# Transformer block with adaptive norms, rotary causal attention and routed low-rank experts

A Trainium2 kernel in Tile, and a series of changes to it. Each change is traced through the code, then its result is given.

`open_up` first projects token block 0 by hand: TensorE accumulates values, keys and queries into six PSUM banks, taken as the two halves of three `sc` tiles, in two passes over the contraction. The remaining blocks, the modulation rows and most output products are generator items whose pieces are issued by `fill`, in `open_up` and between the steps of causal attention. `plan_order` searches a model of the engines for that issue order, and the main loop then emits maxima, scores, weighted sums, denominators and filler pieces letter by letter. ScalarE and VectorE evacuate PSUM and, with GpSimd, apply norms, rotation and softmax parts, and `Stream` objects feed weight and token tiles by DMA from the sync queue. The framework's dependency tracking and pool slots order writers and readers, and the slot counts (`sc` 3, `et` 4, `w` 5, `x` 4, `q` 12) bound how far work runs ahead.

## The inputs

The reference program's inputs, by name, type and shape:

~~~text
L0_attn_x: float32 [1, 2048, 1024]
L0_attn_Wq: float32 [1024, 1024]
L0_attn_Wk: float32 [1024, 256]
L0_attn_Wv: float32 [1024, 256]
L0_attn_Wo: float32 [1024, 1024]
L0_ffn_route_w: float32 [8, 1024]
L0_ffn_A: float32 [8, 16, 1024]
L0_ffn_Bw: float32 [8, 1024, 16]
L0_c: float32 [1, 1024]
L0_wmod: float32 [1024, 6144]
~~~

## The kernel

This version passes the check below. Parts that the changes do not touch are left out, as marked.

~~~python
import collections
import math
from contextlib import ExitStack
import concourse.bass as bass
import concourse.tile as tile
from concourse import mybir
from concourse.masks import make_identity
from concourse._compat import with_exitstack
F32 = mybir.dt.float32
BF16 = mybir.dt.bfloat16
AF = mybir.ActivationFunctionType
ALU = mybir.AluOpType
AX = mybir.AxisListType
PSUM = bass.MemoryType.PSUM
P = 128
T = 2048
D = 1024
NC = D // P
HD = 32
NG = 8
E, R = 8, 16
ER = E * R
QB = 512
NQB = T // QB
TB = 256
EPS = 1e-5
MASKED = -3.0e38
ROPE_BASE = 500000.0
NW = 5
NX = 4
LEAD = 3
# ... lines 32 to 35 left out
FLIP = (("act", 0.9), ("dve", 0.8))
TURN = (("dve", 1.4), ("pool", 2.6))
PAIRED = 4
NORM = ("stats", "root", "step", "apply")
KINDS = {
# ... lines 41 to 51 left out
TAIL = (
# ... lines 53 to 55 left out
PRE = tuple(k for k in NORM for _ in range(2)) + ("mark",)
TO_ENGINE, TO_PE, BETWEEN = 0.25, 0.2, 0.15
class Plan:
    FIELDS = (
# ... lines 60 to 66 left out
ENGINE = {"dve": Plan.DVE, "act": Plan.ACT, "pool": Plan.POOL}
def plan_order(parts, trail, steps, ahead, starts, tiles, ends, rates, gates):
# ... lines 69 to 103 left out
    def start(s, form, ready):
        old = s[FORM]
        if form == "R":
            price = 0.225 if old != "R" else 0.03
        elif form == "C":
            price = 0.14 if old == "R" else 0.16 if old == "W" else 0.03
        else:
            price = 0.22 if old == "R" else 0.16 if old == "C" else 0.06
        s[FORM] = form
        at = s[PE] + price
        return ready if ready > at else at
    def use(s, engine, us, after):
        t = s[engine]
        t = (after if after > t else t) + us
        s[engine] = t
        return t + 0.09
    def read(s, at):
        s[T0], s[T1], s[T2] = s[T1], s[T2], at + TO_PE
    def free_et(s, at, n):
        s[ETS] = s[ETS] + (at + BETWEEN,) * n
    def flush(s):
        while s[LATER]:
            divide(s)
    def divide(s):
        s[LATER] -= 1
        if s[LATER]:
            done = use(s, DVE, 0.83, s[RD] + BETWEEN)
        else:
            s[DIVIDED] = use(s, POOL, 1.27, s[DVE] + 0.09 + BETWEEN)
        s[PATH] = ("V", s[PATH])
# ... lines 134 to 152 left out
    def rows(s):
        n = s[ROWS]
        s[PE] = start(s, "C", max(s[T0], s[MINUS][n])) + 0.3
        s[WORK] += 0.3
        done = use(s, ACT, 0.5, s[PE] + TO_ENGINE)
        read(s, done)
        s[MINUS] = s[MINUS][:n] + (done + TO_PE,) + s[MINUS][n + 1 :]
        s[ROWS] += 1
# ... lines 161 to 178 left out
    def et_ready(s, i):
        return s[READY][i - s[SCORED] + 4]
# ... lines 181 to 198 left out
    def shares(s):
        flush(s)
        n = s[SHARED]
        ready = max(s[T0], s[ACC] + TO_PE, et_ready(s, ends[n] - 1) + TO_PE)
        s[PE] = start(s, "C", ready) + 0.00167 * (QB + 384)
        s[WORK] += 0.00167 * (QB + 384)
        s[ACC_FREE] = s[PE] + TO_ENGINE
        free_et(s, s[PE], 2)
        s[RD] = use(s, ACT, 0.5, s[PE] + TO_ENGINE)
        read(s, s[RD])
        s[LATER] = 5
        s[SHARED] += 1
# ... lines 211 to 238 left out
    def evict(s, who):
        done, after = 0.0, s[PE] + TO_ENGINE
        for e, us in who:
            if e == "pool":
                use(s, POOL, us, done + BETWEEN)
            else:
                done = max(done, use(s, ENGINE[e], us, after))
        return done
# ... lines 247 to 262 left out
    def choices(s):
# ... lines 264 to 266 left out
        if m < len(ahead):
            n = ahead[m][0]
            if s[FILL] >= unit_needs[m][0] and not (m == final[n] and s[ROWS] < n):
                if m - due[s[SCORED]] < 3:
                    found.append((free2, "M", maxima))
        if s[SCORED] < len(tiles):
            n, kc = tiles[s[SCORED]]
            if n < s[ROWS] and s[SCORED] - s[SUMMED] < 2 and not (s[SHARED] < n and kc > 1):
                found.append((max(free2, s[MINUS][n] - 0.8), "S", scores))
        if s[SUMMED] < s[SCORED]:
            n, kc = tiles[s[SUMMED]]
            if not (s[SHARED] < n and kc == 1) and s[FILL] >= sums_need[s[SUMMED] > 0]:
                found.append((et_ready(s, s[SUMMED]) + TO_PE, "P", sums))
        if s[SHARED] < last_step and s[SUMMED] >= ends[s[SHARED]]:
# ... lines 281 to 284 left out
        behind = s[SCORED] == len(tiles)
        if s[TRAIL] < s[KNOWN] and KINDS[trail[s[TRAIL]]][0] and not s[OPEN]:
            found.append((max(s[BANK], s[PART] + TO_PE), "T", follow))
        i = s[FILL]
        if i < len(parts):
            p = parts[i]
            if (
                p.when <= s[NOW] and need[i] <= s[TRAIL] and at[i][2] <= s[TOKENS]
                and len(s[COME]) >= at[i][0]
                and (s[CREDIT] > -3.0 or behind or s[OPEN])
            ):
                found.append((0.0 if s[OPEN] else s[BANK], "F", other))
        return found
    final = {n: m for m, (n, _, _) in enumerate(ahead)}
    due = []
    for n, kc in tiles:
        span = starts[n + 2] - starts[n + 1] if n < last_step else 0.0
        due.append(starts[n + 1] + span * (kc + LEAD) / (4 * (steps[n][0] + 1)))
    due.append(len(ahead))
    s = [0.0] * len(Plan.FIELDS)
    s[FORM], s[OPEN] = "C", False
    for f in (MAXIMA, SCORED, SUMMED, ROWS, SHARED, FILL, TRAIL, LATER):
        s[f] = 0
    s[KNOWN] = known
    s[ETS] = (0.0,) * 4
    s[MINUS] = ()
    s[READY] = (0.0,) * 4
    s[COME] = (0.0,) * NW
    s[CREDIT] = gates["credit"]
    s[TURNED] = gates["turned"]
    s[DVE], s[POOL], s[T2] = gates["busy"]
    s[NOW] = 0
    s[TOKENS] = gates["tokens"]
    s[PATH] = None
    WIDTH, GRAIN = 200, 0.4
    PACE_OTHER, PACE_MAXIMA = 0.3, 1.0
    waiting = {0: [s]}
    key = 0
    top = 0
    best = None
    while key <= top:
        states = waiting.pop(key, ())
        key += 1
        if not states:
            continue
        kept = {}
        for s in states:
# ... lines 332 to 335 left out
            mark = (s[MAXIMA], s[SCORED], s[SUMMED], s[ROWS], s[SHARED], s[FILL], s[TRAIL], s[FORM])
            if mark not in kept or lost < kept[mark][0]:
                kept[mark] = (lost, s)
        for _, s in sorted(kept.values(), key=lambda k: k[0])[:WIDTH]:
            if s[SUMMED] == len(tiles) and s[FILL] == len(parts) and s[TRAIL] == len(trail):
                if best is None or s[PE] < best[PE]:
                    best = s
                continue
# ... lines 344 to 346 left out
            while (
                s[TRAIL] < s[KNOWN] and not KINDS[trail[s[TRAIL]]][0] and s[PART] <= s[PE]
                and tokens_for.get(s[TRAIL], 0) <= s[TOKENS]
            ):
                s = list(s)
                follow(s)
            found = choices(s)
            if not found:
                if s[TRAIL] < s[KNOWN] and not KINDS[trail[s[TRAIL]]][0]:
                    s = list(s)
                    s[PE] = max(s[PE], s[PART])
                    k = max(key - 1, int(s[WORK] / GRAIN))
                    waiting.setdefault(k if k >= key else key, []).append(s)
                    top = max(top, key)
                continue
            soon = min(f[0] for f in found)
            soon = max(soon, s[PE])
            for ready, letter, act in found:
                if ready > soon + 1.5:
                    continue
                new = list(s)
                if letter == "D" or letter == "S" and tiles[new[SCORED]][1] == 0:
                    flush(new)
                if letter != "T":
                    new[PATH] = (letter, new[PATH])
                act(new)
                k = max(key, int(new[WORK] / GRAIN))
                waiting.setdefault(k, []).append(new)
                if k > top:
                    top = k
    order = []
    path = best[PATH]
    while path:
# ... lines 380 to 399 left out
):
    nc = tc.nc
    ctx.enter_context(tc.manual_schedule())
    const = ctx.enter_context(tc.tile_pool(name="const", bufs=1))
    wpool = ctx.enter_context(tc.tile_pool(name="wpool", bufs=NW))
    xpool = ctx.enter_context(tc.tile_pool(name="xpool", bufs=NX))
    qpool = ctx.enter_context(tc.tile_pool(name="qpool", bufs=12))
    one = ctx.enter_context(tc.tile_pool(name="one", bufs=1))
    two = ctx.enter_context(tc.tile_pool(name="two", bufs=2))
    tiny = ctx.enter_context(tc.tile_pool(name="tiny", bufs=4))
    epool = ctx.enter_context(tc.tile_pool(name="epool", bufs=4))
    ps_s = ctx.enter_context(tc.tile_pool(name="ps_s", bufs=3, space=PSUM))
    ps_o = ctx.enter_context(tc.tile_pool(name="ps_o", bufs=1, space=PSUM))
    ps_f = ctx.enter_context(tc.tile_pool(name="ps_f", bufs=1, space=PSUM))
    c_sb = const.tile([P, NC], F32, name="c_sb")
    nc.sync.dma_start(c_sb, c)
    ident = const.tile([P, P], F32, name="ident")
    make_identity(nc, ident)
    silu_c = const.tile([P, NC], F32, name="silu_c")
# ... lines 419 to 425 left out
    silu_p = const.tile([P, NC, HD], F32, name="silu_p")
    nc.gpsimd.memset(silu_p, 0.0)
    nc.vector.tensor_copy(silu_p[:, :, 0], silu_c)
    ones_p = const.tile([P, P], F32, name="ones_p")
    nc.gpsimd.memset(ones_p, 1.0)
    causal = const.tile([P, 1, P], F32, name="causal")
# ... lines 432 to 436 left out
    ramp = const.tile([P, E], F32, name="ramp")
    for e in range(E):
        nc.gpsimd.memset(ramp[:, e : e + 1], float(E - e))
    ident_h = const.tile([P, P], BF16, name="ident_h")
    nc.vector.tensor_copy(ident_h, ident)
    ones_h = const.tile([P, P], BF16, name="ones_h")
    nc.gpsimd.memset(ones_h, 1.0)
    pick = const.tile([P, 4, P], BF16, name="pick")
    later = const.tile([P, 4, P], BF16, name="later")
# ... lines 446 to 454 left out
    nb = const.tile([P, 4, 4, HD], BF16, name="nb")
    nc.gpsimd.memset(nb, 0.0)
    nts = []
    for i in range(2):
        nt = const.tile([P, QB], BF16, tag=f"nt{i}", name=f"nt{i}")
        nc.gpsimd.memset(nt, 0.0)
        nts.append(nt)
    sign = const.tile([P, 1], F32, name="sign")
    rot_sb = two.tile([P, 512], F32, tag="half", name="rot_sb", bufs=3)[:, :P]
# ... lines 464 to 466 left out
    ar_sb = const.tile([P, NC, ER + E], F32, name="ar_sb")
    bw_sb = const.tile([P, D], F32, name="bw_sb")
    gate = const.tile([P, D], F32, name="gate")
    mod_cols = {i: const.tile([P, NC], F32, tag=f"mod{i}", name=f"mod{i}") for i in (0, 1, 3, 4)}
    k_t = const.tile([P, 2, T], F32, name="k_t")
    v_sb = const.tile([P, T // P, NG, HD], F32, name="v_sb")
    q_t = {}
    class Stream:
        def __init__(self, pool, tag, depth):
            self.pool, self.tag, self.depth = pool, tag, depth
            self.loads, self.tiles = [], []
            self.freed = self.used = 0
        def pump(self, most=1 << 30):
            while len(self.tiles) < min(len(self.loads), self.freed + self.depth, most):
                n = len(self.tiles)
                shape, load = self.loads[n]
                t = self.pool.tile(shape, F32, tag=self.tag, name=f"{self.tag}_{n}")
                load(t)
                self.tiles.append(t)
        def take(self, n=1):
            got = self.tiles[self.used : self.used + n]
            assert len(got) == n
            self.used += n
            return got
        def loaded(self):
            return self.used < len(self.tiles)
        def free(self, n=1):
            self.freed += n
            self.pump()
    weights = Stream(wpool, "w", NW)
    tokens = Stream(xpool, "x", NX)
    def want_wmod(i, half):
        for kp in range(NC // 2):
            col = i * D + half * 512
            src = wmod[kp * 2 * P : (kp + 1) * 2 * P, col : col + 512].rearrange(
                "(k p) n -> p k n", p=P
            )
            weights.loads.append(([P, 2, 512], lambda t, s=src: nc.sync.dma_start(t, s)))
    resident = {}
    def load_values_keys(kh):
        rows = slice(kh * 512, (kh + 1) * 512)
        t = epool.tile([P, 4, QB], F32, tag="et", name=f"vk_{kh}")
        for i, w in enumerate((wv, wk)):
            nc.sync.dma_start(
                t[:, :, i * TB : (i + 1) * TB], w[rows, :].rearrange("(k p) n -> p k n", p=P)
            )
        resident["vk", kh] = t
    def load_queries(kh, half):
        for kp in (2 * kh, 2 * kh + 1):
            t = qpool.tile([P, 2, QB], F32, tag="q", name=f"wq_{half}_{kp}")
            nc.sync.dma_start(
                t,
                wq[kp * 2 * P : (kp + 1) * 2 * P, half * 512 : (half + 1) * 512].rearrange(
                    "(k p) n -> p k n", p=P
                ),
            )
            resident["q", half, kp] = t
    def want_qkv():
        for w in (wv, wk):
            for kq in range(2):
                src = w[kq * 512 : (kq + 1) * 512, :].rearrange("(k p) n -> p k n", p=P)
                weights.loads.append(([P, 4, 256], lambda t, s=src: nc.sync.dma_start(t, s)))
        for half in range(2):
            for kp in range(4):
                src = wq[kp * 2 * P : (kp + 1) * 2 * P, half * 512 : (half + 1) * 512].rearrange(
                    "(k p) n -> p k n", p=P
                )
                weights.loads.append(([P, 2, 512], lambda t, s=src: nc.sync.dma_start(t, s)))
    wo_quads = wo.rearrange("(a j h d) n -> a h j d n", a=2, j=4, h=4, d=HD)
    def want_wo(pairs):
        for nh in range(2):
            for mp in pairs:
                def load(t, nh=nh, mp=mp):
                    for i in range(2):
                        m = 2 * mp + i
                        nc.sync.dma_start(
                            t[:, i, :], wo_quads[m // 4, m % 4][:, :, nh * 512 : (nh + 1) * 512]
                        )
                weights.loads.append(([P, 2, 512], load))
    def want_token(t):
        tokens.loads.append(
            ([P, D], lambda s, t=t: nc.sync.dma_start(s, x[t * P : (t + 1) * P, :]))
        )
    dense = [False]
    pair = [True]
    count = [0]
    def bank(name):
        count[0] += 1
        if pair[0] and count[0] % 2:
            return ps_o.tile([P, QB], F32, tag="po", name=f"{name}_{count[0]}")
        if dense[0] and count[0] % 4:
            return ps_s.tile([P, 2, QB], F32, tag="sc", name=f"{name}_{count[0]}")[:, 0, :]
        return ps_f.tile([P, QB], F32, tag="f", name=f"{name}_{count[0]}")
    def by_columns(dst, left, right, start, stop):
        for j in range(4):
            rows = slice(j * HD, (j + 1) * HD)
            nc.tensor.matmul(dst[rows], left[:, rows], right, start=start, stop=stop)
    now = [-1]
    steps = [(qb, m) for qb in range(NQB) for m in range(NG)]
    def norm_stats(xt, name):
        stats = tiny.tile([P, 2, 6], F32, tag="stats", name=f"stats_{name}")
        for h in range(2):
            nc.vector.bn_stats(stats[:, h, :], xt[:, h * 512 : (h + 1) * 512])
        mv = tiny.tile([P, 2], F32, tag="mv", name=f"mv_{name}")
        nc.vector.bn_aggr(mv, stats)
        nc.vector.tensor_scalar_add(mv[:, 1:2], mv[:, 1:2], EPS)
        return mv
    def norm_root(mv, name):
        r0 = tiny.tile([P, 1], F32, tag="r0", name=f"r0_{name}")
        nc.scalar.activation(r0, mv[:, 1:2], AF.Ln)
        nc.scalar.activation(r0, r0, AF.Exp, scale=-0.5)
        return r0
    def norm_step(mv, r0, name):
        t = tiny.tile([P, 1], F32, tag="nw", name=f"nw_{name}")
        nc.vector.tensor_scalar(t, r0, r0, mv[:, 1:2], ALU.mult, ALU.mult)
        nc.vector.tensor_scalar(t, t, -0.5, 1.5, ALU.mult, ALU.add)
        rstd = tiny.tile([P, 1], F32, tag="rstd", name=f"rstd_{name}")
        nc.vector.tensor_scalar(rstd, t, r0, None, ALU.mult)
        off = tiny.tile([P, 1], F32, tag="off", name=f"off_{name}")
        nc.vector.tensor_scalar(off, mv[:, 0:1], rstd, -1.0, ALU.mult, ALU.mult)
        return rstd, off
    def norm_actions(source, target, name):
        st = {}
        def apply():
            norm_apply(target(), source(), *st["scale"])
        return [
            ("stats", lambda: st.update(mv=norm_stats(source(), name))),
            ("root", lambda: st.update(r0=norm_root(st["mv"], name))),
            ("step", lambda: st.update(scale=norm_step(st["mv"], st["r0"], name))),
            ("apply", apply),
        ]
    def norm_apply(xn, xt, rstd, off):
        nc.scalar.activation(xn, xt, AF.Identity, bias=off, scale=rstd)
    def modulate(dst, ps, scale, shift, k):
        if k % 4 != 3 if now[0] == len(steps) else k % 2 == 0:
            nc.scalar.activation(
                dst, ps, AF.Identity, bias=shift[:, k : k + 1], scale=scale[:, k : k + 1]
            )
        else:
            nc.vector.tensor_scalar(
                dst, ps, scale[:, k : k + 1], shift[:, k : k + 1], ALU.mult, ALU.add
            )
    def feature_major(dst, xn, kh, scale, shift, name):
        ps = bank(f"tr_{name}")
        for j in range(4):
            k = kh * 4 + j
            nc.tensor.transpose(ps[:, j * P : (j + 1) * P], xn[:, k * P : (k + 1) * P], ident)
        for j in range(4):
            k = kh * 4 + j
            modulate(dst[:, k, :], ps[:, j * P : (j + 1) * P], scale, shift, k)
    trail = []
    pause = (0.0, True)
    class Modulation:
        when = -1
        def __init__(self, i, half):
            self.i, self.half = i, half
        def plan(self, push):
            slow = 0.2 if self.i in mod_cols else 2.4
            return [
                Part(1.7, "C", True, (("dve", 0.7),), chunks=4, push=push),
                Part(0.9, "W", True, (("dve", slow),), frees=4),
            ]
        def want(self):
            want_wmod(self.i, self.half)
        def pre(self):
            return []
        def main(self, following):
# ... lines 634 to 644 left out
            rows = two.tile([P, 512], F32, tag="half", bufs=3, name=f"rows_{i}_{half}")
# ... lines 646 to 660 left out
            else:
                nc.tensor.matmul(ps, ones_p, rows, start=True, stop=True)
                cols = slice(half * 512, (half + 1) * 512)
                sgn = two.tile([P, 512], F32, tag="half", bufs=3, name=f"gsgn_{i}_{half}")
# ... lines 665 to 673 left out
    def load_rotation(b, n=1):
        cols = slice(b * TB, (b + n) * TB)
        if n == 1:
            cs = one.tile([P, 2, TB], F32, tag="cs", name=f"cs_{b}")
        else:
            cs = one.tile([P, 4, QB], F32, tag="acc", name=f"cs_{b}")[:, :2, :]
        nc.sync.dma_start(cs[:, 0, :], cos[:, cols])
        nc.sync.dma_start(cs[:, 1, :], sin[:, cols])
        for i in range(n):
            cs_of[b + i] = cs[:, :, i * TB : (i + 1) * TB]
        return cs
    def sign_rotation(cs):
        nc.scalar.activation(cs[:, 1, :], cs[:, 1, :], AF.Identity, scale=sign)
    def rotary(ps, dst, b, name):
        cs = cs_of[b]
        tcos = two.tile([P, 2, TB], F32, tag="half", name=f"tcos_{name}", bufs=3)
        swap = two.tile([P, 2, TB], F32, tag="half", name=f"swap_{name}", bufs=3)
        ps3 = ps.rearrange("p (a n) -> p a n", a=2)
        nc.vector.tensor_mul(tcos, ps3, cs[:, 0:1, :].to_broadcast([P, 2, TB]))
        nc.vector.stream_shuffle(
            swap.rearrange("p a n -> p (a n)"), ps, mask=[(i + HD // 2) % HD for i in range(HD)]
        )
        nc.gpsimd.tensor_mul(swap, swap, cs[:, 1:2, :].to_broadcast([P, 2, TB]))
        nc.gpsimd.tensor_add(dst, tcos, swap)
    class Project:
        def __init__(self, b):
            self.b = b
            self.ready = False
            self.when = -1 if b < 2 else 0
            self.chunks = {}
        def plan(self, push):
            held = self.b < 2
            out = []
            for i in range(4):
                out.append(Part(0.45, "W", True, FLIP, mark=(i == 0), token=-(i % 2), pair=held))
            for kind in range(6):
                for i in range(16):
# ... lines 711 to 715 left out
                    else:
                        chunks = 4 if kind % 2 == 0 and i == 0 else 0
                        frees = int(kind % 2 == 1 and i >= 8 and i % 2 == 1)
                    evict = () if not last else TURN if kind else (("act", 0.5),)
                    out.append(
                        Part(0.43, "C", last, evict, chunks=chunks, frees=frees,
                             push=push if last and not kind else (), pair=held and kind < PAIRED)
                    )
            return out
        def want(self):
            if self.b >= 2:
                want_qkv()
            for s in range(2):
                want_token(2 * self.b + s)
        def pre(self):
            b = self.b
            def source(s):
                if s == 0 and not hasattr(self, "xt"):
                    self.xt = tokens.take(2)
                return self.xt[s]
            def finished():
                self.ready = True
            first, second = (
                norm_actions(lambda s=s: source(s), lambda s=s: source(s), f"a_{b}_{s}")
                for s in range(2)
            )
            mixed = [a for pair in zip(first, second) for a in pair]
            return mixed + [("mark", finished)]
        def take(self, kind, n, part=0):
            if self.b >= 2:
                self.chunks[kind] = weights.take(n)
        def free(self):
            if self.b >= 2:
                weights.free()
        def value_weights(self, k):
            if self.b < 2:
                return resident["vk", k // 4][:, k % 4, :TB]
            return self.chunks["v"][k // 4][:, k % 4, :]
        def key_weights(self, k, a):
            if self.b < 2:
                return resident["vk", k // 4][:, k % 4, TB + a * P : TB + (a + 1) * P]
            return self.chunks["k"][k // 4][:, k % 4, a * P : (a + 1) * P]
        def query_weights(self, half, k, col):
            t = resident["q", half, k // 2] if self.b < 2 else self.chunks["q"][k // 2]
            return t[:, k % 2, col : col + HD]
        def start(self):
            self.h_t = one.tile([P, NC, TB], F32, tag="h_t", name=f"h_t_{self.b}")
        def flip(self, s, kh):
            feature_major(
                self.h_t[:, :, s * P : (s + 1) * P], self.xt[s], kh, mod_cols[1], mod_cols[0],
                f"a_{self.b}_{s}_{kh}",
            )
        def first(self, part, k):
            return k == 0 and (part == 0 or self.b > 0)
        def last(self, part, k):
            return k == NC - 1 and (part == 1 or self.b > 0)
        def value(self, ps, s, k):
            by_columns(
                ps[:, s * TB : (s + 1) * TB], self.h_t[:, k, s * P : (s + 1) * P],
                self.value_weights(k), start=self.first(s, k), stop=self.last(s, k),
            )
        def keep_values(self, ps):
            b = self.b
            nc.scalar.copy(
                v_sb[:, 2 * b : 2 * b + 2, :, :], ps.rearrange("p (s g d) -> p s g d", s=2, d=HD)
            )
        def key(self, ps, a, k):
            by_columns(
                ps[:, a * TB : (a + 1) * TB], self.key_weights(k, a), self.h_t[:, k, :],
                start=self.first(a, k), stop=self.last(a, k),
            )
        def keep_keys(self, ps):
            b = self.b
            rotary(ps, k_t[:, :, b * TB : (b + 1) * TB], b, f"k_{b}")
        def query(self, ps, half, h, k):
            a = h % 2
            for j in range(4):
                nc.tensor.matmul(
                    ps[j * HD : (j + 1) * HD, a * TB : (a + 1) * TB],
                    self.query_weights(half, k, j * P + h * HD), self.h_t[:, k, :],
                    start=self.first(a, k), stop=self.last(a, k),
                )
        def query_tiles(self, half, hp):
            key = (self.b // 2, 2 * half + hp)
            if self.b % 2 == 0:
                q_t[key] = qpool.tile([P, 2, QB], F32, tag="q", name=f"q_{key[0]}_{key[1]}")
        def keep_queries(self, ps, half, hp):
            b = self.b
            o = (b % 2) * TB
            dst = q_t[b // 2, 2 * half + hp][:, :, o : o + TB]
            rotary(ps, dst, b, f"q_{b}_{half}_{hp}")
        def main(self, following):
            b = self.b
            while not self.ready:
                yield pause
            if b >= 2:
                cs = load_rotation(b)
            self.start()
            for s in range(2):
                for kh in range(2):
                    self.flip(s, kh)
                    if kh == 1:
                        tokens.free()
                    yield 0.45, True
            if b >= 2:
                sign_rotation(cs)
            self.take("v", 2)
            ps = bank(f"pv_{b}")
            for s in range(2):
                for k in range(NC):
                    self.value(ps, s, k)
                    if s == 1 and k % 4 == 3:
                        self.free()
                    last = s == 1 and k == NC - 1
                    if last:
                        self.keep_values(ps)
# ... lines 832 to 835 left out
            for a in range(2):
                for k in range(NC):
                    self.key(ps, a, k)
                    if a == 1 and k % 4 == 3:
                        self.free()
                    last = a == 1 and k == NC - 1
                    if last:
                        self.keep_keys(ps)
                    yield 0.43, last
            for half in range(2):
                self.take("q", 4)
                for hp in range(2):
# ... lines 848 to 851 left out
                    for a in range(2):
                        for k in range(NC):
                            self.query(ps, half, 2 * hp + a, k)
                            if hp == a == 1 and k % 2 == 1:
# ... lines 856 to 861 left out
    class Output:
        def __init__(self, tiles, pairs=range(4)):
            self.tiles, self.pairs = tiles, pairs
            self.when = tiles[0] // 4 * NG + 2 * pairs[-1] + 3
        def plan(self, push):
            out = []
            count = 2 * len(self.pairs)
# ... lines 869 to 888 left out
        def want(self):
            want_wo(self.pairs)
            if self.pairs[0] == 0:
                for t in self.tiles:
                    want_token(t)
        def pre(self):
            return []
        def main(self, following):
            count = len(self.pairs)
            for nh in range(2):
                w = weights.take(count)
                cols = slice(nh * 512, (nh + 1) * 512)
                for t in self.tiles:
# ... lines 902 to 907 left out
                    for i in range(2 * count):
# ... lines 909 to 916 left out
                        if last:
                            tmp = two.tile(
# ... lines 919 to 927 left out
        def finish(self, t0):
            tiles = {}
            def buffers(s):
                if ("xn", s) not in tiles:
                    tiles["xn", s] = one.tile([P, D], F32, tag="xn", name=f"xn_{t0 + s}")
                return tiles["xn", s]
            def features(s):
                if ("h2", s) not in tiles:
                    tiles["h2", s] = one.tile([P, NC, P], F32, tag="h2", name=f"h2_{t0 + s}")
                return tiles["h2", s]
# ... lines 938 to 944 left out
    def second_half(t, xn, h2):
        xt = x1[t]
        st = {}
        def flip(kh):
            feature_major(h2(), xn(), kh, mod_cols[4], mod_cols[3], f"c_{t}_{kh}")
        def route():
# ... lines 951 to 957 left out
            top = tiny.tile([P, 1], F32, tag="top", name=f"top_{t}")
# ... lines 959 to 961 left out
            first = tiny.tile([P, 1], F32, tag="first", name=f"first_{t}")
            nc.vector.tensor_reduce(first, key, AX.X, ALU.max)
            weight = tiny.tile([P, E], F32, tag="weight", name=f"weight_{t}")
            nc.vector.tensor_scalar(weight, key, first, top, ALU.is_equal, ALU.mult)
            st["wh"] = two.tile([P, E, R], F32, tag="wh", name=f"wh_{t}")
# ... lines 967 to 971 left out
        def flip_wh():
            ps = bank(f"pwh_{t}")[:, :P]
            nc.tensor.transpose(ps, st["wh"].rearrange("p e r -> p (e r)"), ident)
            st["wh_t"] = two.tile([P, P], F32, tag="wh_t", name=f"wh_t_{t}")
            nc.scalar.copy(st["wh_t"], ps)
        def low_rank(nh):
            cols = slice(nh * 512, (nh + 1) * 512)
            ps = bank(f"pf_{t}_{nh}")
            by_columns(ps, st["wh_t"], bw_sb[:, cols], start=True, stop=True)
            nc.vector.tensor_add(xt[:, cols], ps, xt[:, cols])
            if nh == 1:
                nc.sync.dma_start(out[t * P : (t + 1) * P, :], xt)
                tokens.free()
# ... lines 985 to 988 left out
    def finale(step):
# ... lines 990 to 992 left out
        def product(t, nh, m):
            if m == 6:
                sums[t, nh] = bank(f"pz_{t}_{nh}")
            by_columns(
                sums[t, nh], last[:, m % 2, t % 4 * P : (t % 4 + 1) * P], w[nh][:, m % 2, :],
                start=(m == 6), stop=(m == 7),
            )
        def add(t, nh):
            cols = slice(nh * 512, (nh + 1) * 512)
            tmp = two.tile([P, 512], F32, tag="half", name=f"az_{t}_{nh}", bufs=3)
            nc.vector.tensor_mul(tmp, sums.pop((t, nh)), gate[:, cols])
            nc.gpsimd.tensor_add(x1[t][:, cols], tmp, x1[t][:, cols])
        def spare(t):
            et = epool.tile([P, 4, QB], F32, tag="et", name=f"spare_{t}")
            return (
                et[:, 0:2, :].rearrange("p a n -> p (a n)"),
                et[:, 2:4, :].rearrange("p a (c m) -> p (a c) m", m=P),
            )
# ... lines 1011 to 1025 left out
        def issue(i, *parts):
            for part in parts:
                chains[i][part][1]()
# ... lines 1029 to 1061 left out
    def outputs(block):
        return [Output([4 * block + 2 * i, 4 * block + 2 * i + 1]) for i in range(2)]
    opening, second = Project(0), Project(1)
    start_items = [Modulation(i, half) for half in range(2) for i in (1, 0)]
    early, late = outputs(0)
    m = {(i, half): Modulation(i, half) for i in (2, 3, 4, 5) for half in range(2)}
    phases = [
        [second, Project(2), Project(3)],
        [m[2, 0], Project(4), m[2, 1], m[4, 0], Project(5), m[4, 1], m[3, 0]],
        [m[3, 1], m[5, 0], m[5, 1], early, late, Project(6), Project(7)],
# ... lines 1072 to 1079 left out
    def worker():
        for n, item in enumerate(items):
            nxt = items[n + 1] if n + 1 < len(items) else None
            def following(nxt=nxt):
                if nxt is not None and nxt is not second:
                    pre = nxt.pre()
                    if pre:
                        trail.extend(pre)
            while item.when > now[0]:
                yield None, True
            yield from item.main(following)
            done.add(n)
    work = worker()
    def advance():
        step = next(work, None)
        return None if step is None or step[0] is None else step
    def fill(n=1):
        for _ in range(n + 4):
            step = advance()
            assert step is not None
            n -= bool(step[0])
            if not n:
                return step[0]
        raise AssertionError("the next part of an item cannot be issued yet")
    def open_up():
        tokens.pump(2)
        weights.pump()
        for _, act in opening.pre():
            act()
        fill(2)
        load_values_keys(0)
        load_queries(0, 0)
        fill(2)
        opening.start()
        for s in range(2):
            opening.flip(s, 0)
        full = [ps_s.tile([P, 2, QB], F32, tag="sc", name=f"open_{i}") for i in range(3)]
        banks = [t[:, j, :] for t in full for j in range(2)]
        def values(kh):
            for s in range(2):
                for k in range(4 * kh, 4 * kh + 4):
                    opening.value(banks[0], s, k)
        def keys(kh):
            for a in range(2):
                for k in range(4 * kh, 4 * kh + 4):
                    opening.key(banks[1], a, k)
        def queries(kh, i):
            for a in range(2):
                for k in range(4 * kh, 4 * kh + 4):
                    opening.query(banks[2 + i], i // 2, 2 * (i % 2) + a, k)
        values(0)
        keys(0)
        load_queries(0, 1)
        fill(2)
        load_values_keys(1)
        for half in range(2):
            load_queries(1, half)
        tokens.pump()
        cs = load_rotation(0, 2)
        for i in range(4):
            opening.query_tiles(i // 2, i % 2)
        queries(0, 0)
        queries(0, 1)
        fill(2)
        queries(0, 2)
        for s in range(2):
            opening.flip(s, 1)
            tokens.free()
        sign_rotation(cs)
        for _, act in second.pre():
            act()
        queries(0, 3)
        values(1)
        opening.keep_values(banks[0])
        keys(1)
        opening.keep_keys(banks[1])
        for i in range(4):
            queries(1, i)
            opening.keep_queries(banks[2 + i], i // 2, i % 2)
    def quad(m, qb):
        return q_t[qb, m // 2][:, m % 2, :]
    def score_tiles(name):
        return [
            ps_s.tile([P, 2, QB], F32, tag="sc", name=f"{name}_{pr}") for pr in range(2)
        ]
    groups = [(j, slice(j * HD, (j + 1) * HD)) for j in range(4)]
    maxima = {}
    def maxima_units(n):
        qb, m = steps[n]
        def unit(t, kc):
            nk = QB if kc < qb else (t + 1) * P
            if n not in maxima:
                maxima[n] = two.tile([P, 4, 4, NQB], F32, tag="mx", name=f"mx_{n}")
# ... lines 1173 to 1176 left out
            for j, rows in groups:
                nc.tensor.matmul(
                    ps[j // 2][:, j % 2, :nk], q[rows, t * P : (t + 1) * P],
                    k[rows, kc * QB : kc * QB + nk], start=True, stop=not on_pe,
                )
            if on_pe:
# ... lines 1183 to 1189 left out
            for pr in range(2):
                if kc == qb and not on_pe:
                    diag = ps[pr][:, :, t * P : (t + 1) * P]
                    nc.vector.tensor_add(diag, diag, causal.to_broadcast([P, 2, P]))
# ... lines 1194 to 1198 left out
    def split_maxima(n):
        qb, m = steps[n]
        neg = tiny.tile([P, 4, 4], F32, tag="neg", name=f"neg_{n}")
        nc.vector.tensor_reduce(neg, maxima.pop(n)[:, :, :, : qb + 1], AX.X, ALU.max, negate=True)
        rest = tiny.tile([P, 4, 4], F32, tag="rest", name=f"rest_{n}")
        nc.gpsimd.tensor_copy(nb[:, :, :, 0], neg)
        nc.gpsimd.tensor_sub(rest, neg, nb[:, :, :, 0])
        nc.gpsimd.tensor_copy(nb[:, :, :, 1], rest)
        nc.gpsimd.tensor_sub(rest, rest, nb[:, :, :, 1])
        nc.gpsimd.tensor_copy(nb[:, :, :, 2], rest)
    def shift_rows(n):
        ps = ps_s.tile([P, 2, QB], F32, tag="sc", name=f"nt_{n}")[:, 0, :]
        for t in range(4):
            for h, rows in groups:
                nc.tensor.matmul(
                    ps[rows, t * P : (t + 1) * P], nb[:, t, h, :], ident_h, start=True, stop=True
                )
        nc.scalar.copy(nts[n % 2], ps)
    class Attend:
        def __init__(self, n):
            self.n = n
            self.qb, self.m = steps[n]
            self.nk = 4 * (self.qb + 1)
            self.ets = {}
            last = n == len(steps) - 1
            self.adder = nc.vector if last else nc.gpsimd
        def offset(self, kc):
            return max(0, kc * P - self.qb * QB)
        def weights(self, kc):
# ... lines 1228 to 1248 left out
            et = epool.tile([P, 4, QB], F32, tag="et", name=f"et_{self.n}_{kc}")
# ... lines 1250 to 1255 left out
        def weighted_sum(self, kc):
            off, et = self.offset(kc), self.ets[kc]
            if kc == 0:
                self.po = ps_o.tile([P, QB], F32, tag="po", name=f"po_{self.n}")
# ... lines 1260 to 1267 left out
        def accumulate(self, kc):
            off, et = self.offset(kc), self.ets[kc]
            if kc == 1:
                self.acc = one.tile([P, 4, QB], F32, tag="acc", name=f"acc_{self.n}")
                first = self.ets[0]
                if off:
                    self.adder.tensor_copy(self.acc[:, :, :off], first[:, :, :off])
                self.adder.tensor_add(self.acc[:, :, off:], first[:, :, off:], et[:, :, off:])
            elif 1 < kc < self.nk - 2:
                self.adder.tensor_add(self.acc[:, :, off:], self.acc[:, :, off:], et[:, :, off:])
        def denominators(self):
            pd = ps_s.tile([P, 2, QB], F32, tag="sc", name=f"pd_{self.n}")[:, 0, :]
# ... lines 1280 to 1287 left out
            self.rd = one.tile([P, QB], F32, tag="rd", name=f"rd_{self.n}")
            nc.scalar.copy(self.rd, pd)
        def invert(self, i):
            part = self.rd[:, i * P : (i + 1) * P]
            nc.vector.reciprocal(part, part)
        def divide(self):
            q = quad(self.m, self.qb)
            nc.gpsimd.tensor_mul(q, q, self.rd)
# ... lines 1296 to 1299 left out
    ahead, units = [], []
    for n, (qb, m) in enumerate(steps):
        ahead += [(n, t, kc) for t in range(4) for kc in range(qb + 1)]
        units += maxima_units(n)
    starts = [min(i for i, a in enumerate(ahead) if a[0] == n) for n in range(len(steps))]
    starts.append(len(ahead))
    sooner = [0, 1, 4, 5, 2, 3, 6, 7]
    ahead[:8], units[:8] = [ahead[i] for i in sooner], [units[i] for i in sooner]
    final = {n: i for i, (n, _, _) in enumerate(ahead)}
    tiles = [(n, kc) for n in range(len(steps)) for kc in range(4 * (steps[n][0] + 1))]
    attend = [Attend(n) for n in range(len(steps))]
    ends = [sum(s.nk for s in attend[: n + 1]) for n in range(len(steps))]
    parts, phase_ends, costs, held = [], [0], [], {}
    for qb, ph in enumerate(phases):
        for item in ph:
            k = items.index(item) + 1
            nxt = items[k] if k < len(items) else None
            held[item] = len(parts)
            parts += item.plan(PRE if isinstance(nxt, Project) else ())
        phase_ends.append(len(parts))
        new = parts[held[items[items.index(second) + 1]] if qb == 0 else phase_ends[-2] :]
        costs.append(
            sum(p.cost for p in new) + sum(KINDS[k][0] for p in new for k in p.push)
# ... lines 1323 to 1329 left out
    needs = []
    projects = [i for i in items if isinstance(i, Project) and i is not opening]
    for n, t, kc in ahead:
        qb, m = steps[n]
# ... lines 1334 to 1336 left out
            continue
        upto = held[projects[b - 1]] + 4 + 16 * (3 + m // 2)
        needs.append((upto, sum(p.evict == TURN for p in parts[:upto])))
    gates = {
        "units": needs, "sums": (held[second] + 4 + 16 * PAIRED, held[projects[1]]),
        "tokens": tokens.freed + NX, "taken": tokens.used,
        "busy": (1.7, 5.5, 2.0), "turned": (),
        "credit": sum(p.cost for p in parts[: held[projects[1]]]),
    }
    order, plan = plan_order(
        parts, [k for k, _ in trail], steps, ahead, starts, tiles, ends, rates, gates
    )
    later_on = []
    done_of = dict.fromkeys("MSPDRF", 0)
    filled = 0
    for letter in order:
        if letter == "V":
            later_on.pop(0)()
            continue
        if letter == "T":
            trail.pop(0)[1]()
            continue
        i = done_of[letter]
        done_of[letter] += 1
        if letter == "M":
# ... lines 1362 to 1379 left out
        else:
            assert fill() == parts[i].cost, (i, parts[i])
    assert not later_on and not trail and next(work, None) is None
    attend[-1].denominators()
    dense[0] = True
    now[0] = len(steps)
    finale(attend[-1])
def kernel(**inputs):
# ... lines 1388 to 1403 left out
    named = {
        "x": given["L0_attn_x"].reshape(T, D),
        "wq": given["L0_attn_Wq"],
        "wk": given["L0_attn_Wk"],
        "wv": given["L0_attn_Wv"],
# ... lines 1409 to 1419 left out
    for name, v in named.items():
        v = np.ascontiguousarray(v)
        arrays[f"in_{name}_dram"] = v
        args.append(
            nc.dram_tensor(
# ... lines 1425 to 1427 left out
    args.append(nc.dram_tensor("out_0_dram", (T, D), F32, kind="ExternalOutput").ap())
# ... lines 1429 to 1433 left out
~~~

## The check

Each version is built for the chip and then run in the instruction-level simulator with its race detector on. The run must end, and the outputs must be finite and agree with the reference within bounds. A version can fail by a data race (a PSUM bank conflict among them), a semaphore race, a deadlock, NaN or inf, wrong values, a read of memory that it has not written, or a refusal by the build. The simulator fills memory that was never written with NaN and refuses most reads of bytes that still belong to an earlier tile. Tile gives a tile its slot at its first write; tiles of one tag take their slots in the order in which the code first writes them, while other ready work may be reordered; a deadlock over slots is found when the kernel is built.

## Change 1, to the kernel above

~~~diff
--- before.py
+++ after.py
@@ -316,7 +316,7 @@
     s[NOW] = 0
     s[TOKENS] = gates["tokens"]
     s[PATH] = None
-    WIDTH, GRAIN = 200, 0.4
+    WIDTH, GRAIN = 120, 0.4
     PACE_OTHER, PACE_MAXIMA = 0.3, 1.0
     waiting = {0: [s]}
     key = 0
@@ -503,7 +503,7 @@
             )
             weights.loads.append(([P, 2, 512], lambda t, s=src: nc.sync.dma_start(t, s)))
     resident = {}
-    def load_values_keys(kh):
+    def load_resident(kh):
         rows = slice(kh * 512, (kh + 1) * 512)
         t = epool.tile([P, 4, QB], F32, tag="et", name=f"vk_{kh}")
         for i, w in enumerate((wv, wk)):
@@ -511,16 +511,16 @@
                 t[:, :, i * TB : (i + 1) * TB], w[rows, :].rearrange("(k p) n -> p k n", p=P)
             )
         resident["vk", kh] = t
-    def load_queries(kh, half):
-        for kp in (2 * kh, 2 * kh + 1):
-            t = qpool.tile([P, 2, QB], F32, tag="q", name=f"wq_{half}_{kp}")
-            nc.sync.dma_start(
-                t,
-                wq[kp * 2 * P : (kp + 1) * 2 * P, half * 512 : (half + 1) * 512].rearrange(
-                    "(k p) n -> p k n", p=P
-                ),
-            )
-            resident["q", half, kp] = t
+        for half in range(2):
+            for kp in (2 * kh, 2 * kh + 1):
+                t = qpool.tile([P, 2, QB], F32, tag="q", name=f"wq_{half}_{kp}")
+                nc.sync.dma_start(
+                    t,
+                    wq[kp * 2 * P : (kp + 1) * 2 * P, half * 512 : (half + 1) * 512].rearrange(
+                        "(k p) n -> p k n", p=P
+                    ),
+                )
+                resident["q", half, kp] = t
     def want_qkv():
         for w in (wv, wk):
             for kq in range(2):
@@ -765,14 +765,10 @@
                 self.h_t[:, :, s * P : (s + 1) * P], self.xt[s], kh, mod_cols[1], mod_cols[0],
                 f"a_{self.b}_{s}_{kh}",
             )
-        def first(self, part, k):
-            return k == 0 and (part == 0 or self.b > 0)
-        def last(self, part, k):
-            return k == NC - 1 and (part == 1 or self.b > 0)
         def value(self, ps, s, k):
             by_columns(
                 ps[:, s * TB : (s + 1) * TB], self.h_t[:, k, s * P : (s + 1) * P],
-                self.value_weights(k), start=self.first(s, k), stop=self.last(s, k),
+                self.value_weights(k), start=(k == 0), stop=(k == NC - 1),
             )
         def keep_values(self, ps):
             b = self.b
@@ -782,7 +778,7 @@
         def key(self, ps, a, k):
             by_columns(
                 ps[:, a * TB : (a + 1) * TB], self.key_weights(k, a), self.h_t[:, k, :],
-                start=self.first(a, k), stop=self.last(a, k),
+                start=(k == 0), stop=(k == NC - 1),
             )
         def keep_keys(self, ps):
             b = self.b
@@ -793,7 +789,7 @@
                 nc.tensor.matmul(
                     ps[j * HD : (j + 1) * HD, a * TB : (a + 1) * TB],
                     self.query_weights(half, k, j * P + h * HD), self.h_t[:, k, :],
-                    start=self.first(a, k), stop=self.last(a, k),
+                    start=(k == 0), stop=(k == NC - 1),
                 )
         def query_tiles(self, half, hp):
             key = (self.b // 2, 2 * half + hp)
@@ -1107,14 +1103,20 @@
         for _, act in opening.pre():
             act()
         fill(2)
-        load_values_keys(0)
-        load_queries(0, 0)
+        load_resident(0)
+        tokens.pump()
+        cs = load_rotation(0, 2)
         fill(2)
         opening.start()
         for s in range(2):
             opening.flip(s, 0)
-        full = [ps_s.tile([P, 2, QB], F32, tag="sc", name=f"open_{i}") for i in range(3)]
-        banks = [t[:, j, :] for t in full for j in range(2)]
+        sign_rotation(cs)
+        for _, act in second.pre():
+            act()
+        banks = [
+            ps_s.tile([P, 2, QB], F32, tag="sc", name=f"open_{i}")[:, j, :]
+            for i in range(3) for j in range(2)
+        ]
         def values(kh):
             for s in range(2):
                 for k in range(4 * kh, 4 * kh + 4):
@@ -1129,25 +1131,17 @@
                     opening.query(banks[2 + i], i // 2, 2 * (i % 2) + a, k)
         values(0)
         keys(0)
-        load_queries(0, 1)
+        queries(0, 0)
         fill(2)
-        load_values_keys(1)
-        for half in range(2):
-            load_queries(1, half)
-        tokens.pump()
-        cs = load_rotation(0, 2)
+        load_resident(1)
         for i in range(4):
             opening.query_tiles(i // 2, i % 2)
-        queries(0, 0)
         queries(0, 1)
         fill(2)
         queries(0, 2)
         for s in range(2):
             opening.flip(s, 1)
             tokens.free()
-        sign_rotation(cs)
-        for _, act in second.pre():
-            act()
         queries(0, 3)
         values(1)
         opening.keep_values(banks[0])
@@ -1346,6 +1340,7 @@
     order, plan = plan_order(
         parts, [k for k, _ in trail], steps, ahead, starts, tiles, ends, rates, gates
     )
+    print("MODEL", {f: (round(plan[i],1) if isinstance(plan[i],float) else plan[i]) for i,f in enumerate(Plan.FIELDS) if f not in ("path","come","minus")}); print("ORDER","".join(order))
     later_on = []
     done_of = dict.fromkeys("MSPDRF", 0)
     filled = 0
~~~

The change narrows the search to 120, merges the resident loads, moves the second block's preparation earlier in `open_up`, builds `banks` with one tile per entry, replaces `first`/`last` with tests on `k`, and prints the plan. Two things are to be checked: whether every `sc` tile in `banks` keeps a slot until its last read, and whether each half-bank's partial sums survive the other half's `start`.

`banks` now calls `ps_s.tile` once per `(i, j)`: six `sc` tiles, while `ps_s` has `bufs=3`. `values(0)`, `keys(0)` and `queries(0, 0)` write `banks[0]`, `banks[1]` and `banks[2]` and take all three slots. Their readers `keep_values`, `keep_keys` and `keep_queries` come after `values(1)`, `keys(1)` and `queries(1, 0)`.

`queries(0, 1)` writes `banks[3]`, a fourth tile, and waits for a slot. The first slot is released by `keep_values`, which waits for `values(1)`. Under `tc.manual_schedule()` those matmuls stand behind `queries(0, 1)` on TensorE, and the Trainium skill's TensorE page says matmuls start in program order. The circle is closed. The following `fill(2)` is stuck too, so its four `w` chunks and one prefetched chunk keep all five `w` slots and further weight loads wait.

The halves hold a second fault. In `values(0)` the `start=(k == 0)` of `s = 1` clears the whole bank's written bits while half `s = 0` has summed only `k` 0 to 3, so its `k = 4` matmul would overwrite. That matmul lies in `values(1)`, behind the stuck one; the slot deadlock is met first because a deadlock over slots is found when the kernel is built.

Verdict: it deadlocks.

Result: the version deadlocked.

~~~text
DeadlockException: Deadlock detected!
Tile open_1_337 (needed by I-476, InstMatmult from kernel.py::789) is waiting for a slot of tag 'sc' of pool 'ps_s' (bufs=3); all of that tag's slots are held by open_0_334, open_0_335, open_1_336.
Tile w_17_513 (needed by I-514, InstDMACopy from kernel.py::528) is waiting for a slot of tag 'w' of pool 'wpool' (bufs=5); all of that tag's slots are held by w_12_270, w_13_441, w_14_443, w_15_449, w_16_451.
If the tiles on a line above must be live at the same time, raise bufs= for their tag or give some of them another tag.
  line 1424, in kernel: with tile.TileContext(nc) as tc:
~~~

## Change 2, to the kernel above

This one passes the check and is taken as given; later changes start from it.

~~~diff
--- before.py
+++ after.py
@@ -316,7 +316,7 @@
     s[NOW] = 0
     s[TOKENS] = gates["tokens"]
     s[PATH] = None
-    WIDTH, GRAIN = 200, 0.4
+    WIDTH, GRAIN = 120, 0.4
     PACE_OTHER, PACE_MAXIMA = 0.3, 1.0
     waiting = {0: [s]}
     key = 0
@@ -503,7 +503,7 @@
             )
             weights.loads.append(([P, 2, 512], lambda t, s=src: nc.sync.dma_start(t, s)))
     resident = {}
-    def load_values_keys(kh):
+    def load_resident(kh):
         rows = slice(kh * 512, (kh + 1) * 512)
         t = epool.tile([P, 4, QB], F32, tag="et", name=f"vk_{kh}")
         for i, w in enumerate((wv, wk)):
@@ -511,16 +511,16 @@
                 t[:, :, i * TB : (i + 1) * TB], w[rows, :].rearrange("(k p) n -> p k n", p=P)
             )
         resident["vk", kh] = t
-    def load_queries(kh, half):
-        for kp in (2 * kh, 2 * kh + 1):
-            t = qpool.tile([P, 2, QB], F32, tag="q", name=f"wq_{half}_{kp}")
-            nc.sync.dma_start(
-                t,
-                wq[kp * 2 * P : (kp + 1) * 2 * P, half * 512 : (half + 1) * 512].rearrange(
-                    "(k p) n -> p k n", p=P
-                ),
-            )
-            resident["q", half, kp] = t
+        for half in range(2):
+            for kp in (2 * kh, 2 * kh + 1):
+                t = qpool.tile([P, 2, QB], F32, tag="q", name=f"wq_{half}_{kp}")
+                nc.sync.dma_start(
+                    t,
+                    wq[kp * 2 * P : (kp + 1) * 2 * P, half * 512 : (half + 1) * 512].rearrange(
+                        "(k p) n -> p k n", p=P
+                    ),
+                )
+                resident["q", half, kp] = t
     def want_qkv():
         for w in (wv, wk):
             for kq in range(2):
@@ -1107,8 +1107,9 @@
         for _, act in opening.pre():
             act()
         fill(2)
-        load_values_keys(0)
-        load_queries(0, 0)
+        load_resident(0)
+        tokens.pump()
+        cs = load_rotation(0, 2)
         fill(2)
         opening.start()
         for s in range(2):
@@ -1129,16 +1130,11 @@
                     opening.query(banks[2 + i], i // 2, 2 * (i % 2) + a, k)
         values(0)
         keys(0)
-        load_queries(0, 1)
+        queries(0, 0)
         fill(2)
-        load_values_keys(1)
-        for half in range(2):
-            load_queries(1, half)
-        tokens.pump()
-        cs = load_rotation(0, 2)
+        load_resident(1)
         for i in range(4):
             opening.query_tiles(i // 2, i % 2)
-        queries(0, 0)
         queries(0, 1)
         fill(2)
         queries(0, 2)
@@ -1346,6 +1342,7 @@
     order, plan = plan_order(
         parts, [k for k, _ in trail], steps, ahead, starts, tiles, ends, rates, gates
     )
+    print("MODEL", {f: (round(plan[i],1) if isinstance(plan[i],float) else plan[i]) for i,f in enumerate(Plan.FIELDS) if f not in ("path","come","minus")}); print("ORDER","".join(order))
     later_on = []
     done_of = dict.fromkeys("MSPDRF", 0)
     filled = 0
~~~

## Change 3, on top of change 2

~~~diff
--- before.py
+++ after.py
@@ -1114,6 +1114,9 @@
         opening.start()
         for s in range(2):
             opening.flip(s, 0)
+        sign_rotation(cs)
+        for _, act in second.pre():
+            act()
         full = [ps_s.tile([P, 2, QB], F32, tag="sc", name=f"open_{i}") for i in range(3)]
         banks = [t[:, j, :] for t in full for j in range(2)]
         def values(kh):
@@ -1141,9 +1144,6 @@
         for s in range(2):
             opening.flip(s, 1)
             tokens.free()
-        sign_rotation(cs)
-        for _, act in second.pre():
-            act()
         queries(0, 3)
         values(1)
         opening.keep_values(banks[0])
@@ -1342,7 +1342,6 @@
     order, plan = plan_order(
         parts, [k for k, _ in trail], steps, ahead, starts, tiles, ends, rates, gates
     )
-    print("MODEL", {f: (round(plan[i],1) if isinstance(plan[i],float) else plan[i]) for i,f in enumerate(Plan.FIELDS) if f not in ("path","come","minus")}); print("ORDER","".join(order))
     later_on = []
     done_of = dict.fromkeys("MSPDRF", 0)
     filled = 0
~~~

The change moves `sign_rotation(cs)` and the `second.pre()` actions from after the second flips in `open_up` to after the first ones, and removes the plan print. Two things are to be checked: whether both of the second block's token tiles are in `tokens.tiles` when `tokens.take(2)` runs, and whether `cs` is loaded and scaled by `sign` exactly once before `rotary` reads it.

`tokens.pump(2)` creates tiles 0 and 1, and `opening.pre()` takes them, so `used` is 2. The `tokens.pump()` after `load_resident(0)` runs with `freed` 0 and `depth` 4 and creates tiles 2 and 3, the two that `second.want` queues. The moved actions stand after that line, so `take(2)` slices `tiles[2:4]` and its assert holds without either `tokens.free()`. The in-place norms touch only tiles 2 and 3, while `opening.flip(s, 1)` still reads tiles 0 and 1. Each `tiny` norm tag sees two tiles from the opening and two from `second`, which fit `bufs=4`.

`cs = load_rotation(0, 2)` also precedes the moved call, and the tracked dependency makes ScalarE wait for the sine DMA before it scales `cs[:, 1, :]` in place. The later call is deleted, so `sign` is applied once. The first `rotary` on `cs` is in `opening.keep_keys(banks[1])`, further down.

Two `take(2)` calls and two frees remain in `open_up`, so `gates` gives the search the same counts as in the version it starts from. The removed `print` calls change neither `plan` nor `order`.

Verdict: it passes the check.

Result: the version passed the check.

## Change 4, on top of change 2

~~~diff
--- before.py
+++ after.py
@@ -316,7 +316,7 @@
     s[NOW] = 0
     s[TOKENS] = gates["tokens"]
     s[PATH] = None
-    WIDTH, GRAIN = 120, 0.4
+    WIDTH, GRAIN = 200, 0.4
     PACE_OTHER, PACE_MAXIMA = 0.3, 1.0
     waiting = {0: [s]}
     key = 0
@@ -1114,6 +1114,9 @@
         opening.start()
         for s in range(2):
             opening.flip(s, 0)
+        sign_rotation(cs)
+        for _, act in second.pre():
+            act()
         full = [ps_s.tile([P, 2, QB], F32, tag="sc", name=f"open_{i}") for i in range(3)]
         banks = [t[:, j, :] for t in full for j in range(2)]
         def values(kh):
@@ -1141,9 +1144,6 @@
         for s in range(2):
             opening.flip(s, 1)
             tokens.free()
-        sign_rotation(cs)
-        for _, act in second.pre():
-            act()
         queries(0, 3)
         values(1)
         opening.keep_values(banks[0])
~~~

The change returns the search's `WIDTH` to 200 and moves `sign_rotation(cs)` and the `second.pre()` actions to just after the first flips in `open_up`. Two things are to be checked: whether the second block's tokens have been pumped before `tokens.take(2)` asks for them, and whether the order that `plan_order` returns can be issued with every pool slot released in time.

`opening.pre()` takes token tiles 0 and 1, leaving `used` at 2. The `tokens.pump()` after `load_resident(0)` runs with `freed` 0 and `depth` 4, so tiles 2 and 3 exist before the first flips. The moved `second.pre()` comes after those flips, and `take(2)` returns `tiles[2:4]`. `cs` is loaded above `sign_rotation(cs)`, which now runs once, ahead of `opening.keep_keys(banks[1])`, the first reader.

`plan_order` gets `parts`, `trail`, `steps` and `gates`. The `second.pre()` actions are run directly and never enter `trail`. `open_up` still takes four token tiles and frees two, so `tokens.freed + NX` and `tokens.used` do not move. With `WIDTH` at 200 the search has the arguments and width it has in the kernel at the top, which passes, and it returns the same letters. For `et`, for example, its guards hold scores of step `n` with `kc > 1` back while `s[SHARED] < n`, and allow `s[SCORED] - s[SUMMED] < 2`. Two old and two new tiles fill the four slots. The opening's three `sc` tiles are all read by the end of `open_up`, so the loop starts with them released.

Verdict: it passes the check.

Result: the version passed the check.

## Change 5, on top of change 2

~~~diff
--- before.py
+++ after.py
@@ -1114,8 +1114,13 @@
         opening.start()
         for s in range(2):
             opening.flip(s, 0)
-        full = [ps_s.tile([P, 2, QB], F32, tag="sc", name=f"open_{i}") for i in range(3)]
-        banks = [t[:, j, :] for t in full for j in range(2)]
+        sign_rotation(cs)
+        for _, act in second.pre():
+            act()
+        banks = [
+            ps_s.tile([P, 2, QB], F32, tag="sc", name=f"open_{i}")[:, j, :]
+            for i in range(3) for j in range(2)
+        ]
         def values(kh):
             for s in range(2):
                 for k in range(4 * kh, 4 * kh + 4):
@@ -1141,9 +1146,6 @@
         for s in range(2):
             opening.flip(s, 1)
             tokens.free()
-        sign_rotation(cs)
-        for _, act in second.pre():
-            act()
         queries(0, 3)
         values(1)
         opening.keep_values(banks[0])
~~~

The change moves `sign_rotation(cs)` and the `second.pre()` actions to after the first flips in `open_up`, and builds `banks` in one comprehension that calls `ps_s.tile` for each entry. Two things are to be checked: whether the second block's tokens are pumped before `tokens.take(2)` runs, and whether every `sc` tile in `banks` can hold a slot from its first write through its last read.

`tokens.pump()` stands above the first flips. With `freed` 0 and `depth` 4 it creates token tiles 2 and 3, and the opening has taken only 0 and 1, so `take(2)` finds both. `cs` is loaded there too and is scaled once. This place holds.

The new comprehension calls `ps_s.tile` for every `i` and every `j`, so `banks` holds six `sc` tiles, each `[P, 2, QB]` with only one half used. `ps_s` has `bufs=3`. `values(0)`, `keys(0)` and `queries(0, 0)` write the first three and take every slot. The reader of `banks[0]` is `keep_values` after `values(1)`; those of `banks[1]` and `banks[2]` are issued later still.

`queries(0, 1)` first writes `banks[3]` and needs a fourth slot. A slot comes free only after `keep_values`, which needs `values(1)`. Under `tc.manual_schedule()` those matmuls follow `queries(0, 1)`, and the Trainium skill's TensorE page says matmuls start in program order. So each waits for the other. The next `fill(2)` sits behind the same matmul, its four chunks and one prefetched chunk occupy the five `w` slots, and weight loading stops as well.

Verdict: it deadlocks.

Result: the version deadlocked.

~~~text
DeadlockException: Deadlock detected!
Tile open_1_337 (needed by I-476, InstMatmult from kernel.py::793) is waiting for a slot of tag 'sc' of pool 'ps_s' (bufs=3); all of that tag's slots are held by open_0_334, open_0_335, open_1_336.
Tile w_17_513 (needed by I-514, InstDMACopy from kernel.py::528) is waiting for a slot of tag 'w' of pool 'wpool' (bufs=5); all of that tag's slots are held by w_12_270, w_13_441, w_14_443, w_15_449, w_16_451.
If the tiles on a line above must be live at the same time, raise bufs= for their tag or give some of them another tag.
  line 1428, in kernel: with tile.TileContext(nc) as tc:
~~~
